# Flamingo gated cross-attention and ternary FFN block, hand-synchronised across all engines in raw Bass (first version)

A Trainium2 kernel in raw Bass, reviewed for correctness before it was run.

## The reference

~~~python
import numpy as np
import jax
import jax.numpy as jnp
def _softmax(x, axis=-1):
    return jax.nn.softmax(x, axis=axis)
def _gelu(x):
    return jax.nn.gelu(x, approximate=True)
def _silu(x):
    return jax.nn.silu(x)
def _sigmoid(x):
    return jax.nn.sigmoid(x)
def _layernorm(x, axis=-1, eps=1e-05):
    m = jnp.mean(x, axis=axis, keepdims=True)
    v = jnp.var(x, axis=axis, keepdims=True)
    return (x - m) / jnp.sqrt(v + eps)
def _scatter_add(tgt, idx, src, axis=0):
    return tgt.at[idx].add(src)
def _segment_sum(src, seg, n):
    return jax.ops.segment_sum(src, seg, n)
kernel_name = 'mk_flamingo_gated_d1_seqx_r8_b203c1'
def setup_inputs(seed: int=0):
    np.random.seed(seed)
    _w = jnp.asarray
    def _rec_inputs():
        import jax
        import jax.numpy as jnp
        _rk = jax.random.key(seed)
        x = -0.0005207 + 1.001 * jax.random.normal(jax.random.fold_in(_rk, 1), (8, 128, 256), jnp.float32)
        _lenS = 128 - jax.random.randint(jax.random.fold_in(_rk, 7), (8,), 0, max(1, 128 // 4) + 1, jnp.int32)
        _lenS2 = 128 - jax.random.randint(jax.random.fold_in(_rk, 8), (8,), 0, max(1, 128 // 4) + 1, jnp.int32)
        _ctx_2048P = jax.random.normal(jax.random.fold_in(_rk, 11), (8, 16, 256), jnp.float32)
        _ctx_2048c = jax.random.dirichlet(jax.random.fold_in(_rk, 511), 0.3 * jnp.ones((16,), jnp.float32), (8, 128))
        _ctx_2048t = jnp.einsum('bsk,bkd->bsd', _ctx_2048c, _ctx_2048P)
        _ctx_2048t = _ctx_2048t * jax.lax.rsqrt(jnp.mean(jnp.square(_ctx_2048t)) + 1e-12) * 0.953939
        ctx_2048 = -0.000514642 + 1.00011 * (_ctx_2048t + 0.3 * jax.random.normal(jax.random.fold_in(_rk, 611), (8, 128, 256), jnp.float32))
        _g = jax.random.normal(jax.random.fold_in(_rk, 9001), (2, 1), jnp.float32)
        _g = jnp.sign(_g) * jnp.maximum(jnp.abs(_g), 1.0) + (_g == 0) * 1.0
        g_xattn = _g[0]
        g_ffn = _g[1]
        return (x, ctx_2048, g_xattn, g_ffn)
    x, ctx_2048, g_xattn, g_ffn = _rec_inputs()
    def _L0_xattn_setup():
        import jax, jax.numpy as jnp
        import numpy as np
        from math import sqrt
        key = jax.random.key(seed)
        kq, kk, kv = jax.random.split(key, 3)
        B, D, N = (8, 128, 256)
        Q = jax.random.normal(kq, (B, D, N), dtype=jnp.float32)
        K = jax.random.normal(kk, (B, D, N), dtype=jnp.float32)
        V = jax.random.normal(kv, (B, D, N), dtype=jnp.float32)
        return {'Q': Q, 'K': K, 'V': V}
    _L0_xattn_all = _L0_xattn_setup()
    _L0_xattn_in = {k: v for k, v in _L0_xattn_all.items() if k in ()}
    del _L0_xattn_all
    def _L0_ffn_setup():
        import jax, jax.numpy as jnp
        import numpy as np
        EPS = 1e-08
        def _bit_quant(w):
            scale = jnp.maximum(jnp.mean(jnp.abs(w)), EPS)
            w_ternary = jnp.clip(jnp.round(w / scale), -1.0, 1.0)
            return w + jax.lax.stop_gradient(w_ternary - w)
        key = jax.random.key(seed)
        k = jax.random.split(key, 5)
        emb, dff = (256, 1024)
        B, S = (4, 256)
        x = jax.random.normal(k[0], (B, S, emb), dtype=jnp.float32)
        w1 = jax.random.normal(k[1], (dff, emb), dtype=jnp.float32) * 0.02
        b1 = jax.random.normal(k[2], (dff,), dtype=jnp.float32) * 0.02
        w2 = jax.random.normal(k[3], (emb, dff), dtype=jnp.float32) * 0.02
        b2 = jax.random.normal(k[4], (emb,), dtype=jnp.float32) * 0.02
        return {'x': x, 'w1': w1, 'b1': b1, 'w2': w2, 'b2': b2}
    _L0_ffn_all = _L0_ffn_setup()
    _L0_ffn_in = {k: v for k, v in _L0_ffn_all.items() if k in ('w1', 'b1', 'w2', 'b2')}
    del _L0_ffn_all
    return {'x': x, 'ctx_2048': ctx_2048, 'g_xattn': g_xattn, 'g_ffn': g_ffn, 'L0_ffn_w1': _L0_ffn_in['w1'], 'L0_ffn_b1': _L0_ffn_in['b1'], 'L0_ffn_w2': _L0_ffn_in['w2'], 'L0_ffn_b2': _L0_ffn_in['b2']}
def reference(x, ctx_2048, g_xattn, g_ffn, L0_ffn_w1, L0_ffn_b1, L0_ffn_w2, L0_ffn_b2):
    import jax
    import jax.numpy as jnp
    def _L0_xattn_ref(Q, K, V):
        import jax, jax.numpy as jnp
        import numpy as np
        from math import sqrt
        dk = Q.shape[1]
        x = jnp.einsum('bdn,bdm->bnm', Q, K) / sqrt(dk)
        score = jax.nn.sigmoid(x)
        out = jnp.einsum('bvn,bnm->bvm', V, score)
        return out
    def _L0_ffn_ref(x, w1, b1, w2, b2):
        import jax, jax.numpy as jnp
        import numpy as np
        EPS = 1e-08
        def _bit_quant(w):
            scale = jnp.maximum(jnp.mean(jnp.abs(w)), EPS)
            w_ternary = jnp.clip(jnp.round(w / scale), -1.0, 1.0)
            return w + jax.lax.stop_gradient(w_ternary - w)
        w1q = _bit_quant(w1)
        w2q = _bit_quant(w2)
        h = jnp.einsum('bsd,fd->bsf', x, w1q) + b1
        h = jax.nn.gelu(h, approximate=False)
        return jnp.einsum('bsf,df->bsd', h, w2q) + b2
    x = x + jnp.tanh(g_xattn[0]) * _L0_xattn_ref(_layernorm(x, axis=-1), ctx_2048, ctx_2048)
    x = x + jnp.tanh(g_ffn[0]) * _L0_ffn_ref(_layernorm(x, axis=-1), L0_ffn_w1, L0_ffn_b1, L0_ffn_w2, L0_ffn_b2)
    return x
_drawn_inputs = setup_inputs
def setup_inputs(seed=0):
    import zlib
    import numpy as np
    out = dict(_drawn_inputs(seed))
    spreads = {}
    factors = {'L0_ffn_b1': 38.022, 'L0_ffn_b2': 64.0}
    for name, (base, spread) in spreads.items():
        noise = np.random.default_rng([zlib.crc32(name.encode()), seed]).standard_normal(out[name].shape)
        drawn = base * np.exp(spread * noise) if base else spread * noise
        out[name] = jnp.asarray(drawn.astype(out[name].dtype))
    for name, factor in factors.items():
        out[name] = (out[name] * factor).astype(out[name].dtype)
    return out
~~~

## The kernel

A first version; none has passed the check yet.

The kernel computes both residual branches in one launch: layernorm, sigmoid attention over the context, a tanh gate, then a second layernorm and a ternary-weight GELU feed-forward with its own gate. Every engine runs its own software-pipelined stream, tied together by counting semaphores. The eight PSUM banks are shared in turn by scores, PV, transposes, weight transposes and FFN products. Activations are split into F32R high and low parts against exact ternary weights, so the FFN runs on fast matmuls with nearly fp32 accuracy. Pool takes the reciprocal square roots and the folded output bias.

~~~python
from contextlib import ExitStack
import concourse.bass as bass
from concourse import mybir
F32 = mybir.dt.float32
F32R = mybir.dt.float32r
BF16 = mybir.dt.bfloat16
ALU = mybir.AluOpType
ACT = mybir.ActivationFunctionType
P = 128
def flamingo_gated_block(
    nc: bass.Bass,
    x: bass.AP,
    ctx_kv: bass.AP,
    g_xattn: bass.AP,
    g_ffn: bass.AP,
    w1: bass.AP,
    b1: bass.AP,
    w2: bass.AP,
    b2: bass.AP,
    out: bass.AP,
):
    B, D, N = x.shape
    F = w1.shape[0]
    NC = N // P
    FC = F // P
    TOKENS = B * D
    PAIRS = B // 2
    GROUP = 512
    NG = TOKENS // GROUP
    BPG = GROUP // D
    HALF_W = FC // 2
    SM_SCALE = float(D) ** -0.5
    LN_EPS = 1e-5
    QUANT_EPS = 1e-8
    HALF_MEAN = 0.5 / (F * N)
    assert D == P and N == 2 * P and F % (2 * P) == 0 and TOKENS % GROUP == 0
    with ExitStack() as stack:
        def sb(name, shape, dt=F32):
            return stack.enter_context(nc.sbuf_tensor(name, shape, dt))
        def sem(name):
            return stack.enter_context(nc.semaphore(name))
        x_sb = sb("x_sb", [P, B, N])
        c_sb = sb("c_sb", [P, B, N])
        w1_sb = sb("w1_sb", [P, FC, N])
        w2_sb = sb("w2_sb", [P, NC, F])
        b1_sb = sb("b1_sb", [P, FC])
        b2_sb = sb("b2_sb", [P, N])
        gates = sb("gates", [P, 2])
        ident = sb("ident", [P, P])
        ident16 = sb("ident16", [P, P], BF16)
        ones = sb("ones", [P, P])
        neg_half = sb("neg_half", [P, B])
        stats1 = sb("stats1", [P, B, 6])
        mv1 = sb("mv1", [P, B, 2])
        var1 = sb("var1", [P, B])
        rstd1 = sb("rstd1", [P, B])
        q_sb = sb("q_sb", [P, B, N])
        ctxT = sb("ctxT", [P, B, NC, P])
        PR = 3
        probs = sb("probs", [P, PR, NC, N])
        tg = sb("tg", [P, 2])
        x1 = sb("x1", [P, B, N])
        stats2 = sb("stats2", [P, B, 6])
        mv2 = sb("mv2", [P, B, 2])
        var2 = sb("var2", [P, B])
        rstd2 = sb("rstd2", [P, B])
        z_sb = sb("z_sb", [P, B, N])
        zT_hi = sb("zT_hi", [P, NC, TOKENS], F32R)
        zT_lo = sb("zT_lo", [P, NC, TOKENS], F32R)
        w_abs = sb("w_abs", [P, F * N // P], BF16)
        row_abs = sb("row_abs", [P, 2])
        thr = sb("thr", [P, 2])
        neg_thr = sb("neg_thr", [P, 2])
        below = sb("below", [P, F * N // P], BF16)
        t1 = sb("t1", [P, FC, N], BF16)
        t2 = sb("t2", [P, NC, F], BF16)
        w1T = sb("w1T", [P, NC, FC, P], F32R)
        w2T = sb("w2T", [P, FC, N], F32R)
        GR = 3
        act = sb("act", [P, GR, GROUP])
        act_hi = sb("act_hi", [P, NG, FC, GROUP], F32R)
        act_lo = sb("act_lo", [P, NG, FC, GROUP], F32R)
        b2g = sb("b2g", [P, N])
        x1b = sb("x1b", [P, B, N])
        out_sb = q_sb
        banks = [stack.enter_context(nc.psum_tensor(f"bank{i}", [P, 512], F32)) for i in range(8)]
        score_ps = [banks[0], banks[1]]
        pv_ps = [banks[2], banks[3]]
        tr_ps = [banks[4], banks[5]]
        wt_ps = [banks[6], banks[7]]
        h_ps = [banks[6], banks[7], banks[0], banks[1]]
        NH = len(h_ps)
        o_ps = [banks[2], banks[3]]
        x_loads = [(0, 1), (1, 2), (2, 4), (4, 8)]
        load_of = [next(i for i, (a, b) in enumerate(x_loads) if a <= n < b) for n in range(B)]
        x_in = [sem(f"x_in{i}") for i in range(len(x_loads))]
        c_in = [sem(f"c_in{i}") for i in range(len(x_loads))]
        w1_in, w2_in = sem("w1_in"), sem("w2_in")
        g1_in, g2_in, b1_in, b2_in = sem("g1_in"), sem("g2_in"), sem("b1_in"), sem("b2_in")
        ident_zero, ident_one, ident_ready, const_ready = (
            sem("ident_zero"), sem("ident_one"), sem("ident_ready"), sem("const_ready"))
        stats1_done, mv1_done, var1_done, rstd1_done, q_done = (
            sem("stats1_done"), sem("mv1_done"), sem("var1_done"), sem("rstd1_done"), sem("q_done"))
        ctx_tr, ctxT_done = sem("ctx_tr"), sem("ctxT_done")
        scores_done, probs_done, pv_done = sem("scores_done"), sem("probs_done"), sem("pv_done")
        tg_done, x1_done = sem("tg_done"), sem("x1_done")
        stats2_done, mv2_done, var2_done, rstd2_done, z_done = (
            sem("stats2_done"), sem("mv2_done"), sem("var2_done"), sem("rstd2_done"), sem("z_done"))
        z_tr, zhi_done, zlo_done = sem("z_tr"), sem("zhi_done"), sem("zlo_done")
        abs_done, mean_done, thr_done = sem("abs_done"), sem("mean_done"), sem("thr_done")
        below_done, tern_done = sem("below_done"), sem("tern_done")
        w_tr, wT_done = sem("w_tr"), sem("wT_done")
        h_done, act_done, hi_done, lo_done = sem("h_done"), sem("act_done"), sem("hi_done"), sem("lo_done")
        b2g_done, x1b_done, o_done, out_done, stored = (
            sem("b2g_done"), sem("x1b_done"), sem("o_done"), sem("out_done"), sem("stored"))
        x_dram = x.rearrange("b d n -> d b n")
        c_dram = ctx_kv.rearrange("b d n -> d b n")
        out_dram = out.rearrange("b d n -> d b n")
        w1_dram = w1.rearrange("(p j) n -> p j n", j=FC)
        b1_dram = b1.rearrange("(p j) -> p j", j=FC)
        w2_dram = w2.rearrange("(c p) f -> p c f", p=P)
        block = stack.enter_context(nc.Block())
        @block.sync
        def _(sp):
            for i, (a, b) in enumerate(x_loads):
                sp.dma_start(x_sb[:, a:b, :], x_dram[:, a:b, :]).then_inc(x_in[i], 16)
                sp.dma_start(c_sb[:, a:b, :], c_dram[:, a:b, :]).then_inc(c_in[i], 16)
            sp.dma_start(w1_sb[:, :, :], w1_dram).then_inc(w1_in, 16)
            sp.dma_start(w2_sb[:, :, :], w2_dram).then_inc(w2_in, 16)
            for b in range(B):
                sp.wait_ge(out_done, b + 1)
                sp.dma_start(out_dram[:, b, :], out_sb[:, b, :]).then_inc(stored, 16)
            sp.wait_ge(stored, 16 * B)
        @block.gpsimd
        def _(pool):
            pool.dma_start(gates[:, 0:1], g_xattn.partition_broadcast(P)).then_inc(g1_in, 16)
            nc.gpsimd.memset(ident[:, :], 0.0).then_inc(ident_zero, 1)
            nc.gpsimd.memset(neg_half[:, :], -0.5).then_inc(const_ready, 1)
            pool.wait_ge(ident_zero, 1)
            nc.gpsimd.affine_select(out=ident[:, :], in_=ident[:, :], compare_op=ALU.not_equal, fill=1.0,
                                    base=0, pattern=[[-1, P]], channel_multiplier=1).then_inc(ident_one, 1)
            def rstd(mv, var, r, mv_sem, var_sem, r_sem, a, b):
                pool.wait_ge(mv_sem, b)
                nc.gpsimd.tensor_scalar(var[:, a:b], mv[:, a:b, 1], LN_EPS, None, ALU.add).then_inc(var_sem, b - a)
                pool.wait_ge(var_sem, b)
                pool.wait_ge(const_ready, 1)
                nc.gpsimd.tensor_tensor(r[:, a:b], var[:, a:b], neg_half[:, a:b], ALU.pow).then_inc(r_sem, b - a)
            rstd(mv1, var1, rstd1, mv1_done, var1_done, rstd1_done, 0, 1)
            pool.dma_start(gates[:, 1:2], g_ffn.partition_broadcast(P)).then_inc(g2_in, 16)
            pool.dma_start(b1_sb[:, :], b1_dram).then_inc(b1_in, 16)
            pool.dma_start(b2_sb[:, :], b2.partition_broadcast(P)).then_inc(b2_in, 16)
            rstd(mv1, var1, rstd1, mv1_done, var1_done, rstd1_done, 1, 2)
            rstd(mv1, var1, rstd1, mv1_done, var1_done, rstd1_done, 2, 4)
            rstd(mv1, var1, rstd1, mv1_done, var1_done, rstd1_done, 4, 8)
            for b in range(B):
                rstd(mv2, var2, rstd2, mv2_done, var2_done, rstd2_done, b, b + 1)
            pool.wait_ge(b2_in, 16)
            pool.wait_ge(tg_done, 1)
            nc.gpsimd.tensor_scalar(b2g[:, :], b2_sb[:, :], tg[:, 1:2], 1.0, ALU.mult, ALU.mult).then_inc(b2g_done, 1)
            pool.wait_ge(b2g_done, 1)
            for b in range(B):
                pool.wait_ge(x1_done, b + 1)
                nc.gpsimd.tensor_tensor(x1b[:, b, :], x1[:, b, :], b2g[:, :], ALU.add).then_inc(x1b_done, 1)
        @block.scalar
        def _(act_e):
            nc.scalar.preload_act_table(ACT.Sigmoid)
            def ctxT_copy(b):
                act_e.wait_ge(ctx_tr, b + 1)
                nc.scalar.activation(ctxT[:, b, :, :], tr_ps[b % 2][:, 0:N].rearrange("p (c v) -> p c v", c=NC),
                                     ACT.Copy).then_inc(ctxT_done, 1)
            def sigmoid(b):
                act_e.wait_ge(scores_done, b + 1)
                if b >= PR:
                    act_e.wait_ge(pv_done, b - PR + 1)
                nc.scalar.activation(probs[:, b % PR, :, :], score_ps[b % 2][:, :].rearrange("p (c m) -> p c m", c=NC),
                                     ACT.Sigmoid, scale=SM_SCALE).then_inc(probs_done, 1)
            def z_hi(k):
                act_e.wait_ge(z_tr, k + 1)
                nc.scalar.activation(
                    zT_hi[:, :, 2 * k * P:(2 * k + 2) * P].rearrange("p c (b t) -> p b c t", b=2),
                    tr_ps[k % 2][:, :].rearrange("p (b c t) -> p b c t", b=2, c=NC), ACT.Copy).then_inc(zhi_done, 1)
            def abs_sum(w, i, w_sem):
                act_e.wait_ge(w_sem, 16)
                if i:
                    act_e.wait_ge(abs_done, i)
                nc.scalar.activation(w_abs[:, :], w, ACT.Abs, accum_out=row_abs[:, i:i + 1]).then_inc(abs_done, 1)
            def wT_copy(dst, i):
                act_e.wait_ge(w_tr, i + 1)
                nc.scalar.activation(dst, wt_ps[i % 2][:, :].bitcast(BF16), ACT.Copy).then_inc(wT_done, 1)
            def gelu(u):
                g, j = divmod(u, FC)
                act_e.wait_ge(h_done, u + 1)
                if u == 0:
                    act_e.wait_ge(b1_in, 16)
                if u >= GR:
                    act_e.wait_ge(lo_done, u - GR + 1)
                nc.scalar.activation(act[:, u % GR, :], h_ps[u % NH][:, :], ACT.Gelu,
                                     bias=b1_sb[:, j:j + 1]).then_inc(act_done, 1)
                nc.scalar.activation(act_hi[:, g, j, :], h_ps[u % NH][:, :], ACT.Gelu,
                                     bias=b1_sb[:, j:j + 1]).then_inc(hi_done, 1)
            ctxT_copy(0)
            sigmoid(0)
            act_e.wait_ge(g1_in, 16)
            act_e.wait_ge(g2_in, 16)
            nc.scalar.activation(tg[:, :], gates[:, :], ACT.Tanh).then_inc(tg_done, 1)
            for b in range(1, B):
                ctxT_copy(b)
                sigmoid(b)
                if b == 4:
                    abs_sum(w1_sb[:, :, :].rearrange("p j n -> p (j n)"), 0, w1_in)
                if b == 3:
                    z_hi(0)
                if b == 5:
                    z_hi(1)
                if b == 6:
                    abs_sum(w2_sb[:, :, :].rearrange("p c f -> p (c f)"), 1, w2_in)
                if b == 7:
                    z_hi(2)
                    for c in range(NC):
                        wT_copy(w1T[:, c, :, :].rearrange("p j f -> p (j f)"), c)
            z_hi(3)
            for u in range(NG * FC):
                gelu(u)
                if u == 2:
                    for h in range(2):
                        wT_copy(w2T[:, h * HALF_W:(h + 1) * HALF_W, :].rearrange("p j d -> p (j d)"), 2 + h)
        @block.vector
        def _(dve):
            nc.vector.memset(ones[:, :], 1.0).then_inc(const_ready, 1)
            dve.wait_ge(ident_one, 1)
            nc.vector.tensor_copy(ident16[:, :], ident[:, :]).then_inc(ident_ready, 1)
            def ln_stats(src, stats, mv, s_sem, mv_sem, b):
                nc.vector.bn_stats(stats[:, b, :], src[:, b, :]).then_inc(s_sem, 1)
                dve.wait_ge(s_sem, b + 1)
                nc.vector.bn_aggr(mv[:, b, :], stats[:, b, :]).then_inc(mv_sem, 1)
            def stats_x(b):
                dve.wait_ge(x_in[load_of[b]], 16)
                ln_stats(x_sb, stats1, mv1, stats1_done, mv1_done, b)
            def normed(dst, src, mv, r, r_sem, d_sem, b):
                dve.wait_ge(r_sem, b + 1)
                nc.vector.tensor_scalar(dst[:, b, :], src[:, b, :], mv[:, b, 0:1], r[:, b:b + 1],
                                        ALU.subtract, ALU.mult).then_inc(d_sem, 1)
            def q_of(b):
                normed(q_sb, x_sb, mv1, rstd1, rstd1_done, q_done, b)
            def residual1(b):
                dve.wait_ge(pv_done, b + 1)
                dve.wait_ge(tg_done, 1)
                nc.vector.scalar_tensor_tensor(out=x1[:, b, :], in0=pv_ps[b % 2][:, 0:N], scalar=tg[:, 0:1],
                                               in1=x_sb[:, b, :], op0=ALU.mult, op1=ALU.add).then_inc(x1_done, 1)
                dve.wait_ge(x1_done, b + 1)
                ln_stats(x1, stats2, mv2, stats2_done, mv2_done, b)
            def z_of(b):
                normed(z_sb, x1, mv2, rstd2, rstd2_done, z_done, b)
            def z_lo(k):
                dve.wait_ge(zhi_done, k + 1)
                tokens = slice(2 * k * P, (2 * k + 2) * P)
                nc.vector.tensor_tensor(
                    zT_lo[:, :, tokens].rearrange("p c (b t) -> p b c t", b=2),
                    tr_ps[k % 2][:, :].rearrange("p (b c t) -> p b c t", b=2, c=NC),
                    zT_hi[:, :, tokens].bitcast(F32).rearrange("p c (b t) -> p b c t", b=2),
                    ALU.subtract).then_inc(zlo_done, 1)
            def threshold(i):
                dve.wait_ge(mean_done, i + 1)
                nc.vector.tensor_scalar(thr[:, i:i + 1], wt_ps[i][:, 0:1], HALF_MEAN, 0.5 * QUANT_EPS,
                                        ALU.mult, ALU.max).then_inc(thr_done, 1)
                nc.vector.tensor_scalar(neg_thr[:, i:i + 1], wt_ps[i][:, 0:1], -HALF_MEAN, -0.5 * QUANT_EPS,
                                        ALU.mult, ALU.min).then_inc(thr_done, 1)
            def ternary(w, t, i, h, n):
                step = F * N // P // n
                part = slice(h * step, (h + 1) * step)
                dve.wait_ge(thr_done, 2 * i + 2)
                nc.vector.tensor_scalar(below[:, part], w[:, part], neg_thr[:, i:i + 1], None,
                                        ALU.is_lt).then_inc(below_done, 1)
                dve.wait_ge(below_done, i * n + h + 1)
                nc.vector.scalar_tensor_tensor(out=t[:, part], in0=w[:, part], scalar=thr[:, i:i + 1],
                                               in1=below[:, part], op0=ALU.is_gt,
                                               op1=ALU.subtract).then_inc(tern_done, 1)
            def ternary1(h):
                ternary(w1_sb[:, :, :].rearrange("p j n -> p (j n)"), t1[:, :, :].rearrange("p j n -> p (j n)"), 0, h, 2)
            def ternary2(h):
                if h == 0:
                    dve.wait_ge(tern_done, 2)
                ternary(w2_sb[:, :, :].rearrange("p c f -> p (c f)"), t2[:, :, :].rearrange("p c f -> p (c f)"), 1, h, 2)
            def act_rest(u):
                g, j = divmod(u, FC)
                dve.wait_ge(act_done, u + 1)
                dve.wait_ge(hi_done, u + 1)
                nc.vector.tensor_tensor(act_lo[:, g, j, :], act[:, u % GR, :], act_hi[:, g, j, :].bitcast(F32),
                                        ALU.subtract).then_inc(lo_done, 1)
            def residual2(b):
                dve.wait_ge(o_done, b + 1)
                dve.wait_ge(x1b_done, b + 1)
                nc.vector.scalar_tensor_tensor(out=out_sb[:, b, :], in0=o_ps[b % 2][:, 0:N], scalar=tg[:, 1:2],
                                               in1=x1b[:, b, :], op0=ALU.mult, op1=ALU.add).then_inc(out_done, 1)
            stats_x(0)
            stats_x(1)
            q_of(0)
            stats_x(2)
            q_of(1)
            stats_x(3)
            for b in range(B):
                if b + 4 < B:
                    stats_x(b + 4)
                if b + 2 < B:
                    q_of(b + 2)
                residual1(b)
                if b >= 1:
                    z_of(b - 1)
                if b == 3:
                    z_lo(0)
                if b == 5:
                    z_lo(1)
                    threshold(0)
                    ternary1(0)
                if b == 6:
                    ternary1(1)
            z_of(B - 1)
            z_lo(2)
            z_lo(3)
            threshold(1)
            ternary2(0)
            ternary2(1)
            for u in range(NG * FC):
                act_rest(u)
                if u >= 2 * FC - 2:
                    pass
            for b in range(B):
                residual2(b)
        @block.tensor
        def _(pe):
            def ctx_transposes(b):
                pe.wait_ge(c_in[load_of[b]], 16)
                if b >= 2:
                    pe.wait_ge(ctxT_done, b - 1)
                for c in range(NC):
                    mm = nc.tensor.transpose(tr_ps[b % 2][:, c * P:(c + 1) * P], c_sb[:, b, c * P:(c + 1) * P],
                                             ident[:, :])
                mm.then_inc(ctx_tr, 1)
            def scores(b):
                pe.wait_ge(q_done, b + 1)
                if b >= 2:
                    pe.wait_ge(probs_done, b - 1)
                for c in range(NC):
                    mm = nc.tensor.matmul(score_ps[b % 2][:, c * N:(c + 1) * N], q_sb[:, b, c * P:(c + 1) * P],
                                          c_sb[:, b, :], start=True, stop=True)
                mm.then_inc(scores_done, 1)
            def pv(b):
                pe.wait_ge(ctxT_done, b + 1)
                pe.wait_ge(probs_done, b + 1)
                if b >= 2:
                    pe.wait_ge(x1_done, b - 1)
                for c in range(NC):
                    mm = nc.tensor.matmul(pv_ps[b % 2][:, 0:N], ctxT[:, b, c, :], probs[:, b % PR, c, :],
                                          start=(c == 0), stop=(c == NC - 1))
                mm.then_inc(pv_done, 1)
            def z_transposes(k):
                pe.wait_ge(z_done, 2 * k + 2)
                if k >= 2:
                    pe.wait_ge(zlo_done, k - 1)
                pe.wait_ge(ctxT_done, min(2 * k + 5, B))
                for b in range(2):
                    for c in range(NC):
                        mm = nc.tensor.transpose(tr_ps[k % 2][:, (2 * b + c) * P:(2 * b + c + 1) * P],
                                                 z_sb[:, 2 * k + b, c * P:(c + 1) * P], ident[:, :])
                mm.then_inc(z_tr, 1)
            def mean(i):
                pe.wait_ge(abs_done, i + 1)
                pe.wait_ge(const_ready, 2)
                nc.tensor.matmul(wt_ps[i][:, 0:1], ones[:, :], row_abs[:, i:i + 1], start=True,
                                 stop=True).then_inc(mean_done, 1)
            def w1_transposes():
                pe.wait_ge(tern_done, 2)
                pe.wait_ge(thr_done, 2)
                for c in range(NC):
                    for j in range(FC):
                        mm = nc.tensor.transpose(wt_ps[c][:, :].bitcast(BF16)[:, j * P:(j + 1) * P],
                                                 t1[:, j, c * P:(c + 1) * P], ident16[:, :])
                    mm.then_inc(w_tr, 1)
            def w2_transposes(h):
                pe.wait_ge(tern_done, 4)
                pe.wait_ge(act_done, 2)
                pe.wait_ge(hi_done, 2)
                by_slot = t2[:, :, :].rearrange("p c (f j) -> p c j f", j=FC)
                for j in range(HALF_W):
                    for c in range(NC):
                        mm = nc.tensor.transpose(
                            wt_ps[h][:, :].bitcast(BF16)[:, (j * NC + c) * P:(j * NC + c + 1) * P],
                            by_slot[:, c, h * HALF_W + j, :], ident16[:, :])
                mm.then_inc(w_tr, 1)
            def up(u):
                g, j = divmod(u, FC)
                if j == 0:
                    pe.wait_ge(zlo_done, (g + 1) * BPG // 2)
                if u == 0:
                    pe.wait_ge(wT_done, 2)
                if u >= NH:
                    pe.wait_ge(hi_done, u - NH + 1)
                elif h_ps[u] in score_ps:
                    pe.wait_ge(probs_done, B)
                tokens = slice(g * GROUP, (g + 1) * GROUP)
                for c in range(NC):
                    for k, part in enumerate((zT_hi, zT_lo)):
                        mm = nc.tensor.matmul(h_ps[u % NH][:, :], w1T[:, c, j, :], part[:, c, tokens],
                                              start=(c == 0 and k == 0), stop=(c == NC - 1 and k == 1))
                mm.then_inc(h_done, 1)
            def down(b):
                g, t = divmod(b, BPG)
                pe.wait_ge(lo_done, (g + 1) * FC)
                if b == 0:
                    pe.wait_ge(wT_done, 4)
                    pe.wait_ge(x1_done, B)
                if b >= 2:
                    pe.wait_ge(out_done, b - 1)
                tokens = slice(t * D, (t + 1) * D)
                for j in range(FC):
                    for k, part in enumerate((act_hi, act_lo)):
                        mm = nc.tensor.matmul(o_ps[b % 2][:, 0:N], part[:, g, j, tokens], w2T[:, j, :],
                                              start=(j == 0 and k == 0), stop=(j == FC - 1 and k == 1))
                mm.then_inc(o_done, 1)
            pe.wait_ge(ident_one, 1)
            ctx_transposes(0)
            scores(0)
            ctx_transposes(1)
            scores(1)
            for b in range(B):
                if b + 2 < B:
                    ctx_transposes(b + 2)
                pv(b)
                if b + 2 < B:
                    scores(b + 2)
                if b == 3:
                    z_transposes(0)
                if b == 4:
                    mean(0)
                if b == 5:
                    z_transposes(1)
                if b == 6:
                    mean(1)
            pe.wait_ge(ident_ready, 1)
            w1_transposes()
            z_transposes(2)
            for u in range(FC):
                up(u)
                if u == 1:
                    z_transposes(3)
            for h in range(2):
                w2_transposes(h)
            for u in range(FC, 2 * FC):
                up(u)
            for b in range(B):
                down(b)
_INS = ["x", "ctx_2048", "g_xattn", "g_ffn", "L0_ffn_w1", "L0_ffn_b1", "L0_ffn_w2", "L0_ffn_b2"]
def kernel(**inputs):
    import numpy as np
    import concourse.bacc as bacc
    from concourse.bass_utils import run_bass_kernel_spmd
    nc = bacc.Bacc("TRN2", target_bir_lowering=False, num_devices=1)
    arrays, args = {}, []
    for name in _INS:
        a = np.ascontiguousarray(inputs[name])
        arrays[f"in_{name}"] = a
        args.append(nc.dram_tensor(f"in_{name}", a.shape, mybir.dt.from_np(a.dtype), kind="ExternalInput").ap())
    shape = inputs["x"].shape
    args.append(nc.dram_tensor("out_x", shape, F32, kind="ExternalOutput").ap())
    flamingo_gated_block(nc, *args)
    r = run_bass_kernel_spmd(nc, [arrays], core_ids=[0])
    return r.results[0]["out_x"]
~~~

## The check

The check is the build for the chip, then a run in the instruction-level simulator with its race detector on. The run must end, and the outputs must be finite and agree with the reference within bounds. The ways it can end:

A. it passes
B. a data race: two accesses to the same memory (SBUF, PSUM or DRAM) that nothing orders, a PSUM bank conflict among them
C. a semaphore race: a wait that different increments can meet, or an increment or clear that is not ordered with a wait and can change what the wait sees
D. deadlock or hang: instructions wait on each other for ever, whether the build finds the cycle, the simulator stops, or the run times out
E. NaN or inf turns up in an output or on the way
F. wrong values: finite, but they differ from the reference by more than the check allows
G. a read of memory that was never written or still holds another tile's data, or an access out of bounds
H. the build refuses the kernel: no space, an operand or instruction that the hardware rules do not allow, or a check of the builder such as low-precision accumulation
I. the chip stops the program with an error

## The review, before the run

**Program order against waits, Pool and DVE (least trusted).** Pool's stream is fixed. It runs `rstd(mv1, ..., 0, 1)`, `1, 2`, `2, 4`, `4, 8`, and only then the `mv2` loop. The `4, 8` call begins with `pool.wait_ge(mv_sem, b)`, which is `mv1_done >= 8`.

- Before its loop DVE runs `stats_x(0..3)`. Trip b=0 adds `stats_x(4)` and trip b=1 adds `stats_x(5)`, so `mv1_done` is 6.
- Still in trip b=1, `if b >= 1: z_of(b - 1)` runs `z_of(0)`, which waits `rstd2_done >= 1`.
- Only Pool's `mv2` loop raises `rstd2_done`, and it sits behind `mv1_done >= 8`.
- The two missing counts come from `stats_x(6)` in trip 2 and `stats_x(7)` in trip 3, both behind the blocked `z_of(0)`.

This is a closed cycle that no timing can avoid. PE then stops at `scores(4)` on `q_done >= 5`, and SP stops on `out_done >= 1`. The Trainium skill's "Debugging Trainium Hangs" page lists an unsatisfiable set of semaphore waits as a basic cause of a hang.

**ACT against PE, an independent second cycle.** ACT runs `z_hi(0)` at b=3, after `ctxT_copy(3)` and `sigmoid(3)`, so `ctxT_done` is 4. `z_hi(0)` waits `z_tr >= 1`. PE's `z_transposes(0)` first waits `ctxT_done >= min(2 * k + 5, B)`, which is 5. The fifth increment is `ctxT_copy(4)`, later in ACT's own stream.

**A third cycle.** After `gelu(2)` ACT waits `w_tr >= 3` for the w2 copy. PE issues `w2_transposes` after `up(7)`, and `up(7)` needs `hi_done >= 4`, which is `gelu(3)`, behind that copy.

**PSUM reuse that would race if execution got there.**
- `ctx_transposes(6)` rewrites `tr_ps[0]` after `ctxT_done >= 5`, with no wait on `zlo_done`. `z_hi(0)` and `z_lo(0)` may still be reading that bank.
- `w1_transposes` overwrites `wt_ps[1]` after `thr_done >= 2`, but `threshold(1)` reads the second mean from that bank and needs `thr_done >= 4` first.
- `w2_transposes` waits `hi_done >= 2`, although banks 6 and 7 then hold h for u=4 and u=5.

All of these lie behind the first cycle.

**Early semaphore doubt.** `const_ready` is raised by Pool's `neg_half` memset and by DVE's `ones` memset, and Pool waits only for 1. By then Pool has waited `mv1_done` and `var1_done`, later increments on each engine's stream. If in-order completion counts, both memsets are already done. If not, this could be reported before the hang.

**Build.** SBUF adds up to about 200 KiB per partition, under the roughly 208 KiB that the Trainium skill's "SBUF — State Buffer" page gives as usable. PSUM uses exactly eight 2 KiB banks. There are under 70 semaphores. `tensor_tensor` with `ALU.pow` on Pool and compute increments of 2 and 4 (`then_inc(var_sem, b - a)`) are the less usual forms.

**Checked and sound.**
- Loads: each `x_in` and `c_in` piece has its own semaphore, and `stored` is waited only at its total.
- Attention: q against c contracts over d, `ctxT` contracts over n, and the scale is 128^-0.5.
- FFN: the hidden index p*8+j agrees in `w1_dram`, `b1_dram` and `by_slot`, and the w2T columns (j*2+c)*128 match its copy.
- Ternary: `is_gt` minus `is_lt` at half the mean matches round-half-even with clipping, and no scale is applied afterwards, as in the reference.
- PSUM flags: the two score matmuls each open with `start=True` on disjoint columns and never accumulate, so the clear is harmless.
- dtypes: transpose outputs match their inputs, and F32R operands are written as F32R.
- Uninitialised reads: none found before the stall.

A 0.01, B 0.04, C 0.07, D 0.79, E 0.01, F 0.01, G 0.01, H 0.05, I 0.01

Forecast: D.

## The result

The version deadlocked.

~~~text
DeadlockException: Deadlock detected!
simulate(): machine quiescent with 11 timeline(s) still parked — deadlock:
  core 0 I-106: parked on SemWait { wait: SyncWait { sync_type: semaphore, id: 119, ant_name: Some("mv1_done"), wait_mode: sem_ge_imm, wait_value: Some(8), wait_reg: None }, receive_overhead_ns: 8 }
  core 0 I-195: parked on SemWait { wait: SyncWait { sync_type: semaphore, id: 135, ant_name: Some("z_tr"), wait_mode: sem_ge_imm, wait_value: Some(1), wait_reg: None }, receive_overhead_ns: 8 }
  core 0 I-197: parked on DeviceAcquire { device: Engine { engine: Activation, component: WAIT_STAGE }, role: OTHER, parts: DeviceParts { mask: 65535, mode: 0 } }
  core 0 I-199: parked on DeviceAcquire { device: Engine { engine: Activation, component: WAIT_STAGE }, role: OTHER, parts: DeviceParts { mask: 65535, mode: 0 } }
  core 0 I-349: parked on SemWait { wait: SyncWait { sync_type: semaphore, id: 133, ant_name: Some("rstd2_done"), wait_mode: sem_ge_imm, wait_value: Some(1), wait_reg: None }, receive_overhead_ns: 7 }
  core 0 I-351: parked on DeviceAcquire { device: Engine { engine: DVE, component: WAIT_STAGE }, role: OTHER, parts: DeviceParts { mask: 65535, mode: 0 } }
  core 0 I-353: parked on DeviceAcquire { device: Engine { engine: DVE, component: WAIT_STAGE }, role: OTHER, parts: DeviceParts { mask: 65535, mode: 0 } }
  core 0 I-355: parked on DeviceAcquire { device: Engine { engine: DVE, component: WAIT_STAGE }, role: OTHER, parts: DeviceParts { mask: 65535, mode: 0 } }
  core 0 I-357: parked on DeviceAcquire { device: Engine { engine: DVE, component: WAIT_STAGE }, role: OTHER, parts: DeviceParts { mask: 65535, mode: 0 } }
  core 0 I-574: parked on SemWait { wait: SyncWait { sync_type: semaphore, id: 122, ant_name: Some("q_done"), wait_mode: sem_ge_imm, wait_value: Some(5), wait_reg: None }, receive_overhead_ns: 12 }
  core 0 I-63: parked on SemWait { wait: SyncWait { sync_type: semaphore, id: 152, ant_name: Some("out_done"), wait_mode: sem_ge_imm, wait_value: Some(1), wait_reg: None }, receive_overhead_ns: 0 }
  Core 0: DVE waits for PL, PL waits for DVE.
  Core 0: DVE is stuck at I-349 (TensorScalarPtr, kernel.py:241): rstd2_done (Sem133) is 0 and must be >= 1. PL I-115 (TensorTensor, kernel.py:147) would add 1, but comes 6 instructions after I-106, where PL is stuck; 7 more instructions would add to it.
[cut]
~~~

## The repair

A later version passed the same check. Against the failing version:

~~~diff
--- before.py
+++ after.py
@@ -87,8 +87,10 @@
         score_ps = [banks[0], banks[1]]
         pv_ps = [banks[2], banks[3]]
         tr_ps = [banks[4], banks[5]]
-        wt_ps = [banks[6], banks[7]]
-        h_ps = [banks[6], banks[7], banks[0], banks[1]]
+        z_ps = [banks[6], banks[7], banks[6], banks[4]]
+        mean_ps = banks[7]
+        wt_ps = [banks[4], banks[5], banks[5], banks[4]]
+        h_ps = [banks[0], banks[1], banks[6], banks[7]]
         NH = len(h_ps)
         o_ps = [banks[2], banks[3]]
         x_loads = [(0, 1), (1, 2), (2, 4), (4, 8)]
@@ -151,9 +153,10 @@
             pool.dma_start(b2_sb[:, :], b2.partition_broadcast(P)).then_inc(b2_in, 16)
             rstd(mv1, var1, rstd1, mv1_done, var1_done, rstd1_done, 1, 2)
             rstd(mv1, var1, rstd1, mv1_done, var1_done, rstd1_done, 2, 4)
-            rstd(mv1, var1, rstd1, mv1_done, var1_done, rstd1_done, 4, 8)
             for b in range(B):
                 rstd(mv2, var2, rstd2, mv2_done, var2_done, rstd2_done, b, b + 1)
+                if b in (0, 2):
+                    rstd(mv1, var1, rstd1, mv1_done, var1_done, rstd1_done, b + 4, b + 6)
             pool.wait_ge(b2_in, 16)
             pool.wait_ge(tg_done, 1)
             nc.gpsimd.tensor_scalar(b2g[:, :], b2_sb[:, :], tg[:, 1:2], 1.0, ALU.mult, ALU.mult).then_inc(b2g_done, 1)
@@ -178,7 +181,7 @@
                 act_e.wait_ge(z_tr, k + 1)
                 nc.scalar.activation(
                     zT_hi[:, :, 2 * k * P:(2 * k + 2) * P].rearrange("p c (b t) -> p b c t", b=2),
-                    tr_ps[k % 2][:, :].rearrange("p (b c t) -> p b c t", b=2, c=NC), ACT.Copy).then_inc(zhi_done, 1)
+                    z_ps[k][:, :].rearrange("p (b c t) -> p b c t", b=2, c=NC), ACT.Copy).then_inc(zhi_done, 1)
             def abs_sum(w, i, w_sem):
                 act_e.wait_ge(w_sem, 16)
                 if i:
@@ -186,7 +189,7 @@
                 nc.scalar.activation(w_abs[:, :], w, ACT.Abs, accum_out=row_abs[:, i:i + 1]).then_inc(abs_done, 1)
             def wT_copy(dst, i):
                 act_e.wait_ge(w_tr, i + 1)
-                nc.scalar.activation(dst, wt_ps[i % 2][:, :].bitcast(BF16), ACT.Copy).then_inc(wT_done, 1)
+                nc.scalar.activation(dst, wt_ps[i][:, :].bitcast(BF16), ACT.Copy).then_inc(wT_done, 1)
             def gelu(u):
                 g, j = divmod(u, FC)
                 act_e.wait_ge(h_done, u + 1)
@@ -215,13 +218,13 @@
                 if b == 6:
                     abs_sum(w2_sb[:, :, :].rearrange("p c f -> p (c f)"), 1, w2_in)
                 if b == 7:
-                    z_hi(2)
                     for c in range(NC):
                         wT_copy(w1T[:, c, :, :].rearrange("p j f -> p (j f)"), c)
+            z_hi(2)
             z_hi(3)
             for u in range(NG * FC):
                 gelu(u)
-                if u == 2:
+                if u == FC - 1:
                     for h in range(2):
                         wT_copy(w2T[:, h * HALF_W:(h + 1) * HALF_W, :].rearrange("p j d -> p (j d)"), 2 + h)
         @block.vector
@@ -256,14 +259,14 @@
                 tokens = slice(2 * k * P, (2 * k + 2) * P)
                 nc.vector.tensor_tensor(
                     zT_lo[:, :, tokens].rearrange("p c (b t) -> p b c t", b=2),
-                    tr_ps[k % 2][:, :].rearrange("p (b c t) -> p b c t", b=2, c=NC),
+                    z_ps[k][:, :].rearrange("p (b c t) -> p b c t", b=2, c=NC),
                     zT_hi[:, :, tokens].bitcast(F32).rearrange("p c (b t) -> p b c t", b=2),
                     ALU.subtract).then_inc(zlo_done, 1)
             def threshold(i):
                 dve.wait_ge(mean_done, i + 1)
-                nc.vector.tensor_scalar(thr[:, i:i + 1], wt_ps[i][:, 0:1], HALF_MEAN, 0.5 * QUANT_EPS,
+                nc.vector.tensor_scalar(thr[:, i:i + 1], mean_ps[:, 0:1], HALF_MEAN, 0.5 * QUANT_EPS,
                                         ALU.mult, ALU.max).then_inc(thr_done, 1)
-                nc.vector.tensor_scalar(neg_thr[:, i:i + 1], wt_ps[i][:, 0:1], -HALF_MEAN, -0.5 * QUANT_EPS,
+                nc.vector.tensor_scalar(neg_thr[:, i:i + 1], mean_ps[:, 0:1], -HALF_MEAN, -0.5 * QUANT_EPS,
                                         ALU.mult, ALU.min).then_inc(thr_done, 1)
             def ternary(w, t, i, h, n):
                 step = F * N // P // n
@@ -309,15 +312,16 @@
                 if b == 3:
                     z_lo(0)
                 if b == 5:
+                    threshold(0)
                     z_lo(1)
-                    threshold(0)
                     ternary1(0)
                 if b == 6:
                     ternary1(1)
+                if b == 7:
+                    threshold(1)
             z_of(B - 1)
             z_lo(2)
             z_lo(3)
-            threshold(1)
             ternary2(0)
             ternary2(1)
             for u in range(NG * FC):
@@ -355,22 +359,27 @@
                 mm.then_inc(pv_done, 1)
             def z_transposes(k):
                 pe.wait_ge(z_done, 2 * k + 2)
-                if k >= 2:
-                    pe.wait_ge(zlo_done, k - 1)
-                pe.wait_ge(ctxT_done, min(2 * k + 5, B))
+                if k == 1:
+                    pe.wait_ge(thr_done, 2)
+                if k == 2:
+                    pe.wait_ge(zlo_done, 1)
+                if k == 3:
+                    pe.wait_ge(wT_done, 1)
                 for b in range(2):
                     for c in range(NC):
-                        mm = nc.tensor.transpose(tr_ps[k % 2][:, (2 * b + c) * P:(2 * b + c + 1) * P],
+                        mm = nc.tensor.transpose(z_ps[k][:, (2 * b + c) * P:(2 * b + c + 1) * P],
                                                  z_sb[:, 2 * k + b, c * P:(c + 1) * P], ident[:, :])
                 mm.then_inc(z_tr, 1)
             def mean(i):
                 pe.wait_ge(abs_done, i + 1)
                 pe.wait_ge(const_ready, 2)
-                nc.tensor.matmul(wt_ps[i][:, 0:1], ones[:, :], row_abs[:, i:i + 1], start=True,
+                if i == 1:
+                    pe.wait_ge(zlo_done, 2)
+                nc.tensor.matmul(mean_ps[:, 0:1], ones[:, :], row_abs[:, i:i + 1], start=True,
                                  stop=True).then_inc(mean_done, 1)
             def w1_transposes():
                 pe.wait_ge(tern_done, 2)
-                pe.wait_ge(thr_done, 2)
+                pe.wait_ge(ctxT_done, B)
                 for c in range(NC):
                     for j in range(FC):
                         mm = nc.tensor.transpose(wt_ps[c][:, :].bitcast(BF16)[:, j * P:(j + 1) * P],
@@ -378,13 +387,14 @@
                     mm.then_inc(w_tr, 1)
             def w2_transposes(h):
                 pe.wait_ge(tern_done, 4)
-                pe.wait_ge(act_done, 2)
-                pe.wait_ge(hi_done, 2)
+                pe.wait_ge(wT_done, 2)
+                if h == 1:
+                    pe.wait_ge(zlo_done, 4)
                 by_slot = t2[:, :, :].rearrange("p c (f j) -> p c j f", j=FC)
                 for j in range(HALF_W):
                     for c in range(NC):
                         mm = nc.tensor.transpose(
-                            wt_ps[h][:, :].bitcast(BF16)[:, (j * NC + c) * P:(j * NC + c + 1) * P],
+                            wt_ps[2 + h][:, :].bitcast(BF16)[:, (j * NC + c) * P:(j * NC + c + 1) * P],
                             by_slot[:, c, h * HALF_W + j, :], ident16[:, :])
                 mm.then_inc(w_tr, 1)
             def up(u):
@@ -395,8 +405,12 @@
                     pe.wait_ge(wT_done, 2)
                 if u >= NH:
                     pe.wait_ge(hi_done, u - NH + 1)
-                elif h_ps[u] in score_ps:
+                elif u < 2:
                     pe.wait_ge(probs_done, B)
+                elif u == 2:
+                    pe.wait_ge(zlo_done, 3)
+                else:
+                    pe.wait_ge(thr_done, 4)
                 tokens = slice(g * GROUP, (g + 1) * GROUP)
                 for c in range(NC):
                     for k, part in enumerate((zT_hi, zT_lo)):
@@ -430,9 +444,8 @@
                     scores(b + 2)
                 if b == 3:
                     z_transposes(0)
-                if b == 4:
+                if b == 5:
                     mean(0)
-                if b == 5:
                     z_transposes(1)
                 if b == 6:
                     mean(1)
~~~

## Which parts matter

Each of these was run through the same check:

- only the part of the repair at lines 189 to 224 (from `nc.scalar.activation(dst, wt_ps[i % 2][:, :].bitcast(BF16), ACT.Copy).`) of the failing version: was refused by the build ("IndexError: list index out of range /   line 465, in kernel: flamingo_gated_block(nc, *args) /   line 164, in flamingo_gated_block: @block.scalar")
- only the part of the repair at lines 387 to 435 (from `wt_ps[h][:, :].bitcast(BF16)[:, (j * NC + c) * P:(j * NC + c + 1) * P]`) of the failing version: was refused by the build ("IndexError: list index out of range /   line 468, in kernel: flamingo_gated_block(nc, *args) /   line 329, in flamingo_gated_block: @block.tensor")
- the repair without its part at lines 259 to 313 (from `tr_ps[k % 2][:, :].rearrange("p (b c t) -> p b c t", b=2, c=NC),`) of the failing version: read memory that it had not written, or went out of bounds ("RuntimeError: Attempt to read data for psum tensor bank4 (id: 5) accessed memory that's partially uninitialized")
- the repair without its part at lines 369 to 382 (from `nc.tensor.matmul(wt_ps[i][:, 0:1], ones[:, :], row_abs[:, i:i + 1], st`) of the failing version: read memory that it had not written, or went out of bounds ("RuntimeError: Attempt to read data for psum tensor bank7 (id: 8) accessed memory that's uninitialized")
- the repair without its part at lines 387 to 435 (from `wt_ps[h][:, :].bitcast(BF16)[:, (j * NC + c) * P:(j * NC + c + 1) * P]`) of the failing version: failed with a data race ("PsumBankConflict: PSUM bank conflict (core 0): PE WRITE(bank6) and the earlier Activation READ(bank6) both use PSUM bank 6, partitions 0-31, and nothing orders them: the earlier instruction is Activation instruction #24 and engine PE is only synchronized with Activation instructions through #23. Two engines may not access one 2048-byte PSUM bank within the same 32-partition quadrant at the same time, reads included and whether or not their bytes overlap (here partitions 0-127 on Activation and 0-127 on PE): the bank is one single-ported RAM per partition")
- only the part of the repair at lines 90 to 181 (from `wt_ps = [banks[6], banks[7]]`) of the failing version: deadlocked, as before

## Why

**Fault: Pool's program order against DVE's.** Pool runs `rstd(mv1, ..., 4, 8)` before its `mv2` loop. That call first waits for `mv1_done >= 8`. The loop after it is the only source of `rstd2_done`.

DVE runs `stats_x(0)` to `stats_x(3)`, then `stats_x(4)` in trip 0 and `stats_x(5)` in trip 1, so `mv1_done` is 6. Still in trip 1, `z_of(b - 1)` runs `z_of(0)`, which waits for `rstd2_done >= 1`. `stats_x(6)` and `stats_x(7)` come in trips 2 and 3, behind that wait.

So DVE's wait precedes the increments Pool needs, and Pool's wait precedes the increment DVE needs. The tool shows both ends: I-106 on `mv1_done` for 8, and I-349 on `rstd2_done`, which "is 0 and must be >= 1". Its "7 more instructions" are the other seven `mv2` calls.

PE is stuck at `scores(4)`, because `q_of(0)` to `q_of(3)` leave `q_done` at 4. SP waits for `out_done`. Neither closes the cycle.

**Cure of the first cycle.** The repair deletes the `4, 8` call. It issues `rstd(mv1, ..., b + 4, b + 6)` after `mv2` trips 0 and 2. Pool now raises `rstd2_done` to 1 before it asks for `mv1_done >= 6`, which DVE reaches before `z_of(0)`. It asks for 8 only after `rstd2_done` is 3, and `stats_x(7)` opens DVE's trip 3. This is a real cure: the order changed and no wait was dropped.

**It is not sufficient.** The run with only the part at lines 90 to 181 contains this edit and still deadlocked. By count the next cycle is ACT against PE:
- On ACT, `z_hi(0)` at b=3 waits for `z_tr >= 1` and precedes `ctxT_copy(4)`.
- On PE, `z_transposes(0)` waits for `ctxT_done >= 5` before it raises `z_tr`. Only `ctxT_copy(4)` gives the fifth count.

ACT's I-195 was already parked on `z_tr`. The same pattern recurs at k=1, which asks for 7 when ACT has given 6.

The k=0 wait could not simply be deleted, because bank 4 still held context 4 for `ctxT_copy(4)`. The repair gives z a bank list of its own, `z_ps`, which uses a context bank only at k=3, and replaces the `ctxT_done` wait with a wait on the bank's earlier user where there is one (k=0 has none).

**Third cycle, by count.** ACT's w2 copy after `gelu(2)` waits for `w_tr >= 3`. PE issues `w2_transposes` after `up(7)`, which needs `hi_done >= 4` from `gelu(3)`, behind the copy. `if u == FC - 1` moves the copy after `gelu(7)`. No run isolates this.

**Most of the rest is PSUM ownership made consistent.**
- Without lines 259 to 313, `z_lo(0)` reads bank 4, where only 256 columns were written.
- Without lines 369 to 382, `threshold(0)` reads bank 7, which nothing had written.
- Without lines 387 to 435, `up(2)` writes bank 6 with no wait. Counting ACT's activations without the table preload, number 24 is `z_hi(2)` and 23 is the second w1 copy, which matches the tool.
- The two `IndexError` runs only show that new `wt_ps` indices need the longer list. They say nothing about the deadlock.

Moving `threshold(0)` before `z_lo(1)` belongs to the new layout: `z_transposes(1)` now waits for `thr_done >= 2`. By count, leaving `z_hi(2)` ahead of the w1 copies would make no cycle, so that move is not part of the cure (not run).

**Not settled.** The partial run's deadlock text is not printed, so naming the second cycle there rests on counting. The races in the failing version's bank reuse lie behind the stall and were not run.

## On a chip

Yes, by the code: the waits are unsatisfiable whatever the timing, since Pool and DVE each hold the other's missing increment behind a blocked wait. The Trainium skill's "Debugging Trainium Hangs" page lists unsatisfiable semaphore waits among the causes of a hang, so a timeout is to be expected; no chip run is shown.

## The review in hindsight

The review was right. The deciding step was to count `mv1_done` at the point where DVE first needs Pool's second-norm result: 6 against the 8 in Pool's `4, 8` call, with the missing two behind `z_of(0)`. It also named PE's stop at `q_done >= 5` and SP's at `out_done >= 1`, both as printed.

Its second cycle fits the run in which Pool's order was repaired and the kernel still deadlocked.

There are small flaws. It checked only k=0 of `z_transposes`. At k=1 the wait is for 7 while ACT has given 6, which is another cycle. Bank 5 then holds context 7, so even 7 is one short of the 8 that `ctxT_copy(7)` would give (not run). It also listed `z_hi(0)` as unordered against `ctx_transposes(6)`. `z_hi(0)` precedes `ctxT_copy(4)` on ACT, so `ctxT_done >= 5` covers it, and only `z_lo(0)` is uncovered.

The doubts about `const_ready`, the `pow` on Pool and the increments of 2 were harmless: the passing version keeps all of them.

## What to carry to other kernels

In a hand-synchronised pipeline, write each engine's stream in order and, at every wait, compare the count already issued with the count asked for; a batched wait for the last items, placed ahead of work whose result the producer waits for before it issues those items, is a cycle. After finding one cycle keep counting, since the run with Pool's order repaired still deadlocked. When a wait that closes a cycle protects a shared PSUM bank, move the buffer or the order and move every reader, writer and wait with it: the three runs of the repair without one of its parts each gave an uninitialised read or a bank conflict.
